# A change to a kernel

A Trainium2 kernel in Tile for eight cores. Each change is traced through the code before it is run; then its result is given, and at the end why.

## The inputs

From the reference program:

~~~python
kernel_name = 'mk_prb_d1_jaxref_r4_27c7b6'
~~~

The reference program's inputs, by name, type and shape, before any split over the cores:

~~~text
L0_attn_x: bfloat16 [4, 1024, 256]
L0_attn_W: bfloat16 [512, 256]
L0_ffn_Wq: bfloat16 [256, 256]
L0_ffn_Wk_c: bfloat16 [256, 64]
L0_ffn_Wv_c: bfloat16 [256, 64]
L0_ffn_Wk: bfloat16 [64, 256]
L0_ffn_Wv: bfloat16 [64, 256]
L0_ffn_Wo: bfloat16 [256, 256]
L0_ffn_W_shared_in: bfloat16 [256, 1024]
L0_ffn_W_shared_out: bfloat16 [512, 256]
L0_ffn_W1_shared: bfloat16 [256, 1024]
L0_ffn_W2_experts: bfloat16 [8, 512, 256]
L0_ffn_Wg_gate: bfloat16 [256, 2]
L0_ffn_We_gate: bfloat16 [256, 8]
L0_ffn_group_bias: bfloat16 [2]
L0_ffn_expert_bias: bfloat16 [8]
L0_ffn_norm1_w: bfloat16 [256]
L0_ffn_norm2_w: bfloat16 [256]
~~~

## The kernel

This version passes the check below. Parts that the changes do not touch are left out, as marked.

~~~python
import numpy as np
import concourse.bass as bass
import concourse.tile as tile
from concourse import mybir
BF = mybir.dt.bfloat16
HF = mybir.dt.float16
F32 = mybir.dt.float32
ALU = mybir.AluOpType
ACTF = mybir.ActivationFunctionType
AX = mybir.AxisListType
SHIFT2 = 30.0
LMIN, LMAX = 1e-30, 1e30
def input_shard_spec():
    return {"L0_attn_x": (("core_a", "core_b"), None, None)}
def _tables():
    inv = 1.0 / 10000.0 ** (np.arange(0, 16, 2, dtype=np.float64) / 16)
    pos = np.arange(1024, dtype=np.float64)
    ang = pos[:, None] * inv[None, :]
    sin, cos = np.sin(ang), np.cos(ang)
    c16 = np.repeat(cos, 2, axis=1).T
    sgn = np.where(np.arange(16) % 2 == 0, -1.0, 1.0)[:, None]
    s16 = np.repeat(sin, 2, axis=1).T * sgn
    tk, tq = [], []
    for h in range(2):
        own = np.concatenate([np.arange(128) + 128 * (2 * i + h) for i in range(4)])
        oth = np.concatenate([np.arange(128) + 128 * (2 * i + 1 - h) for i in range(4)])
        order = np.concatenate([own, oth])
        t = np.concatenate([c16[:, order], s16[:, order]], 0)
        tk.append(np.tile(t, (4, 1)))
        cs = np.stack([c16[:, own], s16[:, own]], 0) * 0.25
        tq.append(cs.reshape(2, 16, 4, 128).transpose(3, 2, 0, 1))
    tk = np.stack(tk).astype(np.float16)
    tq = np.stack(tq).astype(np.float16)
    k = np.arange(128)
    tri = (k[:, None] <= k[None, :]).astype(np.float16)
    msk = np.stack([np.stack([tri, np.full((128, 128), float(h))], 1) for h in range(2)]).astype(np.float16)
    return tk, tq, msk
def kernel(tc, ins, outs):
    nc = tc.nc
    out = outs[0]
    I = {k.replace("L0_", ""): v for k, v in ins.items()}
    tk_np, tq_np, msk_np = _tables()
    d_tk = nc.inline_tensor(tk_np, name="tabk")
    d_tq = nc.inline_tensor(tq_np, name="tabq")
    d_msk = nc.inline_tensor(msk_np, name="maskd")
    d_idh = nc.inline_tensor(np.eye(128, dtype=np.float16), name="ident16")
    d_idf = nc.inline_tensor(np.eye(128, dtype=np.float32), name="ident32")
    tl = (np.arange(4)[None, :] < np.arange(4)[:, None]).astype(np.float32)
    d_tl = nc.inline_tensor(np.broadcast_to(tl.reshape(1, 1, 16), (128, 2, 16)).copy(), name="trilow")
    from contextlib import ExitStack
    with ExitStack() as es:
        cst = es.enter_context(tc.sbuf_pool(name="cst", bufs=1))
        work = es.enter_context(tc.sbuf_pool(name="work", bufs=4))
        pp = es.enter_context(tc.sbuf_pool(name="pp", bufs=12))
        ps = es.enter_context(tc.psum_pool(name="ps", bufs=1))
        uid = [0]
        def at(off, shape, dt, nm):
            uid[0] += 1
            return ps.tile(shape, dt, offset=off, name=f"{nm}_{uid[0]}")
        def bank(b, shape, dt, nm):
            return at(2048 * b, shape, dt, nm)
        scr = cst.tile([128, 2], F32, name="scr")
        nc.vector.memset(scr[:], 1.0)
        nc.scalar.activation(scr[:, 0:1], scr[:, 0:1], ACTF.Sqrt)
        pid = nc.sync.partition_id()
        h = nc.sync.snap(pid % 2, min_val=0, max_val=1)
        ho = nc.sync.snap(1 - h, min_val=0, max_val=1)
        x = I["attn_x"][0].rearrange("(i t p) d -> t p i d", t=2, p=128)
        x_all = cst.tile([128, 8, 256], BF, name="x_all")
        nc.sync.dma_start(out=x_all[:, 0:4, :], in_=x[bass.ds(h, 1)].squeeze(0))
        nc.sync.dma_start(out=x_all[:, 4:8, :], in_=x[bass.ds(ho, 1)].squeeze(0))
        kp = lambda a: a.rearrange("(k p) c -> p k c", p=128)
        idh = cst.tile([128, 128], HF, name="idh")
        nc.scalar.dma_start(out=idh[:], in_=d_idh[:, :])
        wkvc = cst.tile([128, 2, 128], BF, name="wkvc")
        nc.scalar.dma_start(out=wkvc[:, :, 0:64], in_=kp(I["ffn_Wk_c"][:, :]))
        nc.scalar.dma_start(out=wkvc[:, :, 64:128], in_=kp(I["ffn_Wv_c"][:, :]))
        wk_n = cst.tile([64, 256], BF, name="wk_n")
        nc.scalar.dma_start(out=wk_n[:], in_=I["ffn_Wk"][:, :])
        wq = cst.tile([128, 2, 256], BF, name="wq")
        nc.scalar.dma_start(out=wq[:], in_=kp(I["ffn_Wq"][:, :]))
        tk = cst.tile([128, 1024], HF, name="tk")
        nc.sync.dma_start(out=tk[:], in_=d_tk[bass.ds(h, 1), :, :].squeeze(0))
        tq = cst.tile([128, 4, 2, 16], HF, name="tq")
        nc.sync.dma_start(out=tq[:], in_=d_tq[bass.ds(h, 1), :, :, :, :].squeeze(0))
        wv = cst.tile([128, 256], BF, name="wv")
        nc.vector.memset(wv[0:64, :], 0.0)
        nc.sync.dma_start(out=wv[64:128, :], in_=I["ffn_Wv"][:, :])
        msk = cst.tile([128, 2, 128], HF, name="msk")
        nc.sync.dma_start(out=msk[:], in_=d_msk[bass.ds(h, 1), :, :, :].squeeze(0))
        w_at = cst.tile([128, 4, 256], BF, name="w_at")
        nc.sync.dma_start(out=w_at[:], in_=kp(I["attn_W"][:, :]))
        wo = cst.tile([128, 4, 256], BF, name="wo")
        nc.gpsimd.memset(wo[:], 0.0)
        wo_d = I["ffn_Wo"][:, :].rearrange("(c j e) d -> j e c d", j=4, e=16)
        for j in range(4):
            nc.sync.dma_start(out=wo[32 * j:32 * j + 16, :, :], in_=wo_d[j])
        n1 = cst.tile([128, 256], BF, name="n1")
        nc.sync.dma_start(out=n1[:], in_=I["ffn_norm1_w"][:].partition_broadcast(128))
        n2 = cst.tile([128, 256], BF, name="n2")
        nc.sync.dma_start(out=n2[:], in_=I["ffn_norm2_w"][:].partition_broadcast(128))
        gw = cst.tile([128, 2, 10], BF, name="gw")
        nc.sync.dma_start(out=gw[:, :, 0:2], in_=kp(I["ffn_Wg_gate"][:, :]))
        nc.sync.dma_start(out=gw[:, :, 2:10], in_=kp(I["ffn_We_gate"][:, :]))
        gb = cst.tile([128, 10], BF, name="gb")
        nc.sync.dma_start(out=gb[:, 0:2], in_=I["ffn_group_bias"][:].partition_broadcast(128))
        nc.sync.dma_start(out=gb[:, 2:10], in_=I["ffn_expert_bias"][:].partition_broadcast(128))
        trl = cst.tile([128, 2, 16], F32, name="trl")
        nc.sync.dma_start(out=trl[:], in_=d_tl[:, :, :])
        win = cst.tile([128, 2, 2, 1024], BF, name="win")
        nc.sync.dma_start(out=win[:, :, 0, :], in_=kp(I["ffn_W_shared_in"][:, :]))
        nc.sync.dma_start(out=win[:, :, 1, :], in_=kp(I["ffn_W1_shared"][:, :]))
        wso = cst.tile([128, 4, 256], BF, name="wso")
        nc.sync.dma_start(out=wso[:], in_=kp(I["ffn_W_shared_out"][:, :]))
        w2 = cst.tile([128, 4, 8, 256], BF, name="w2")
        for e in range(8):
            nc.sync.dma_start(out=w2[:, :, e, :], in_=kp(I["ffn_W2_experts"][e]))
        V = cst.tile([128, 8, 16, 32], HF, name="V")
        nc.gpsimd.memset(V[:, :, :, 16:32].rearrange("p s h e -> p (s h) e"), 1.0)
        mh = cst.tile([128, 4], F32, name="mh")
        nc.gpsimd.memset(mh[:], -0.5)
        onesb = cst.tile([128, 1], BF, name="onesb")
        nc.vector.memset(onesb[:], 1.0)
        idb = cst.tile([128, 128], BF, name="idb")
        wkab = cst.tile([128, 16, 2, 16], BF, name="wkab")
        nc.vector.memset(wkab[64:128], 0.0)
        wkab_f = wkab[:].rearrange("p h t e -> p (h t e)")
        def prep():
            wk_v = wk_n[:].rearrange("p (h e) -> p h e", e=16)
            wk_s = wk_n[:].rearrange("p (h e t) -> p h e t", e=8, t=2)
            nc.gpsimd.tensor_copy(wkab[0:64, :, 0, :], wk_v)
            kd = wkab[0:64, :, 1, :].rearrange("p h (e t) -> p h e t", t=2)
            nc.gpsimd.tensor_copy(kd[:, :, :, 0], wk_s[:, :, :, 1])
            nc.gpsimd.tensor_copy(kd[:, :, :, 1], wk_s[:, :, :, 0])
            nc.gpsimd.tensor_copy(idb[:], idh[:])
            nc.gpsimd.tensor_scalar(n1s[:], n1[:], 16.0, None, op0=ALU.mult)
            nc.gpsimd.tensor_scalar(n2s[:], n2[:], 16.0, None, op0=ALU.mult)
        def rsqrt(o, i, eps, n):
            t = work.tile([128, n], F32, name=f"rt{n}")
            nc.gpsimd.tensor_scalar(t[:], i, eps, None, op0=ALU.add)
            nc.gpsimd.tensor_tensor(o, t[:], mh[:, 0:n], op=ALU.pow)
        xn = cst.tile([128, 8, 256], HF, name="xn")
        xnT = cst.tile([128, 2, 1024], HF, name="xnT")
        mv = cst.tile([128, 8, 2], F32, name="mv")
        sd = cst.tile([128, 8], F32, name="sd")
        rs = cst.tile([128, 8], F32, name="rs")
        nb = cst.tile([128, 8], F32, name="nb")
        kvcT = cst.tile([128, 1024], HF, name="kvcT")
        kT = [cst.tile([128, 1024], HF, name=f"kT{c}") for c in range(4)]
        qT = [cst.tile([128, 4, 128], HF, name=f"qT{t}") for t in range(4)]
        li1 = cst.tile([128, 4], F32, name="li1")
        linv = cst.tile([128, 17, 4], F32, name="linv")
        n1s = cst.tile([128, 256], F32, name="n1s")
        n2s = cst.tile([128, 256], F32, name="n2s")
        base = cst.tile([128, 4, 256], F32, name="base")
        w1T = cst.tile([128, 2, 256], BF, name="w1T")
        GT = cst.tile([128, 2, 512], HF, name="GT")
        oT1 = cst.tile([128, 2, 512], BF, name="oT1")
        P1 = [cst.tile([128, 2, (4 - j) * 128], BF, name=f"P1_{j}") for j in range(4)]
        res = cst.tile([128, 4, 256], BF, name="res")
        ons = [cst.tile([128, 4, 32], HF, name=f"on{i}") for i in range(4)]
        for o in ons:
            nc.gpsimd.memset(o[:], 0.0)
        every = [cst.tile([128, 8, 256], BF, name=f"every{i}") for i in range(4)]
        okall = cst.tile([128, 8, 1], F32, name="okall")
        ones32 = cst.tile([128, 1], F32, name="ones32")
        nc.vector.memset(ones32[:], 1.0)
        flag = cst.tile([1, 1], mybir.dt.int32, name="flag")
        ces = ExitStack()
        cc = ces.enter_context(tc.collective(replica_groups=[list(range(8))], shared_outs=[e[:] for e in every] + [okall[:]], sems=5))
        ov_out = out.rearrange("b (i h p) d -> i p b h d", h=2, p=128)
        PE, ACT, DVE, POOL = "pe", "act", "dve", "pool"
        nodes = {}
        H = {}
        def N(name, eng, dur, deps, fn, prio=50, bank=None, free=None):
            nodes[name] = dict(name=name, eng=eng, dur=dur, deps=list(deps), fn=fn, prio=prio, bank=bank, free=free, order=len(nodes))
        cw = lambda cols: 0.5 * cols + 20
        def f_nb():
            nc.vector.scalar_tensor_tensor(nb[:], mv[:, :, 0], -1.0, rs[:], op0=ALU.mult, op1=ALU.mult)
        def f_xn(s):
            if s == 7:
                nc.scalar.activation(xn[:, s, :], x_all[:, s, :], ACTF.Identity, bias=nb[:, s:s + 1], scale=rs[:, s:s + 1])
            else:
                nc.vector.tensor_scalar(xn[:, s, :], x_all[:, s, :], mv[:, s, 0:1], rs[:, s:s + 1], op0=ALU.subtract, op1=ALU.mult)
        def f_tr(g, k, off):
            tp = H["tr", g, k] = at(off, [128, 4, 128], HF, "tp")
            for j in range(4):
                nc.tensor.transpose(tp[:, j, :], xn[:, 4 * g + j, k * 128:(k + 1) * 128], idh[:])
        def f_trc(g, k):
            dst = xnT[:, k, 512 * g:512 * g + 512]
            src = H["tr", g, k][:].rearrange("p a b -> p (a b)")
            if k == 0:
                nc.vector.tensor_copy(dst, src)
            else:
                nc.scalar.copy(dst, src)
        def f_kvc(g, off):
            p = H["kvc", g] = at(off, [128, 512], F32, "kvp")
            for k in range(2):
                nc.tensor.matmul(p[:], lhsT=wkvc[:, k, :], rhs=xnT[:, k, 512 * g:512 * g + 512], start=(k == 0), stop=(k == 1))
        def f_kvcc(g):
            nc.scalar.copy(kvcT[:, 512 * g:512 * g + 512], H["kvc", g][:])
        def f_kp(c, g, off):
            p = H["kp", c, g] = at(off, [128, 512], F32, "kp")
            nc.tensor.matmul(p[:], lhsT=wkab_f[:, c * 128:(c + 1) * 128], rhs=kvcT[:, 512 * g:512 * g + 512], start=True, stop=True)
        def f_km(c, g):
            nc.vector.tensor_mul(kT[c][:, 512 * g:512 * g + 512], H["kp", c, g][:], tk[:, 512 * g:512 * g + 512])
        def f_qp(t, off):
            p = H["qp", t] = at(off, [128, 256], F32, "qp")
            for k in range(2):
                nc.tensor.matmul(p[:], lhsT=xnT[:, k, t * 128:(t + 1) * 128], rhs=wq[:, k, :], start=(k == 0), stop=(k == 1))
        def f_qm(t, i):
            p = H["qp", t]
            bc = tq[:, t, i, :].unsqueeze(1).to_broadcast([128, 16, 16])
            if i == 0:
                qc = H["qc", t] = work.tile([128, 16, 16], HF, name="qc")
                nc.vector.tensor_mul(qc[:], p[:].rearrange("p (h e) -> p h e", e=16), bc)
            else:
                qs = H["qs", t] = work.tile([128, 16, 16], HF, name="qs")
                v4 = lambda a: a.rearrange("p h (e t) -> p h e t", t=2)
                nc.vector.tensor_mul(v4(qs[:]), p[:].rearrange("p (h e t) -> p h e t", e=8, t=2)[:, :, :, ::-1], v4(bc))
        def f_qa(t):
            qr = H["qr", t] = work.tile([128, 16, 2, 16], HF, name="qr")
            b2 = lambda a: a[:].unsqueeze(2).to_broadcast([128, 16, 2, 16])
            nc.vector.tensor_add(qr[:], b2(H["qc", t]), b2(H["qs", t]))
        def f_qx(t, off):
            p = H["qx", t] = at(off, [128, 4, 128], HF, "qx")
            for c in range(4):
                nc.tensor.transpose(p[:, c, :], H["qr", t][:, 4 * c:4 * c + 4, :, :].rearrange("p h d e -> p (h d e)"), idh[:])
        def f_qe(t):
            nc.vector.tensor_copy(qT[t][:], H["qx", t][:])
        def f_vp(s2, off):
            p = H["vp", s2] = at(off, [128, 2, 256], F32, "vp")
            for j in range(2):
                s = 2 * s2 + j
                nc.tensor.matmul(p[:, j, :], lhsT=kvcT[:, s * 128:(s + 1) * 128], rhs=wv[:], start=True, stop=True)
        def f_vc(s2):
            o = V[:, 2 * s2:2 * s2 + 2, :, 0:16].rearrange("p s h e -> p (s h) e")
            i = H["vp", s2][:].rearrange("p s (h e) -> p (s h) e", e=16)
            if s2 < 2:
                nc.scalar.copy(o, i)
            else:
                nc.vector.tensor_copy(o, i)
        def f_g(m, off):
            p = H["g", m] = at(off, [128, 512], F32, "gp")
            for k in range(2):
                nc.tensor.matmul(p[:], lhsT=w_at[:, k, m * 128:(m + 1) * 128], rhs=xnT[:, k, 0:512], start=(k == 0), stop=(k == 1))
        def f_gc(m):
            nc.vector.tensor_copy(GT[:, m, :], H["g", m][:])
        def f_w(off):
            tp = H["w"] = at(off, [128, 2, 2, 128], BF, "wtp")
            for m in range(2):
                for e in range(2):
                    nc.tensor.transpose(tp[:, m, e, :], w_at[:, 2 + e, m * 128:(m + 1) * 128], idb[:])
        def f_wc():
            nc.vector.tensor_copy(w1T[:], H["w"][:].rearrange("p m a b -> p m (a b)"))
        def f_s1(j, off):
            W = (4 - j) * 128
            sc = H["s1", j] = at(off[0], [128, 2, 512], F32, "sc1")
            for o in range(2):
                s = j + 4 * o
                for k in range(2):
                    nc.tensor.matmul(sc[:, o, 0:W], lhsT=xnT[:, k, s * 128:(s + 1) * 128], rhs=GT[:, k, j * 128:512], start=(k == 0), stop=(k == 1))
        def f_e1(j):
            nc.scalar.activation(P1[j][:], H["s1", j][:, :, 0:(4 - j) * 128], ACTF.Exp)
        def f_mk(j):
            nc.gpsimd.tensor_mul(P1[j][:, :, 0:128], P1[j][:, :, 0:128], msk[:])
        def f_o(m, q, off):
            p = H["o", m, q] = at(off, [128, 256], F32, "op")
            jm = 2 * q + 2
            for j in range(jm):
                lo = max(j, 2 * q)
                for o in range(2):
                    nc.tensor.matmul(p[:, (lo - 2 * q) * 128:256], lhsT=xn[:, j + 4 * o, m * 128:(m + 1) * 128],
                                     rhs=P1[j][:, o, (lo - j) * 128:(2 * q + 2 - j) * 128],
                                     start=(j == 0 and o == 0), stop=(j == jm - 1 and o == 1))
        def f_oc(m, q):
            nc.vector.tensor_copy(oT1[:, m, 256 * q:256 * q + 256], H["o", m, q][:])
        def f_l(off):
            p = H["l"] = at(off, [128, 4], F32, "lp")
            for i in range(4):
                for j in range(i + 1):
                    for o in range(2):
                        nc.tensor.matmul(p[:, i:i + 1], lhsT=P1[j][:, o, (i - j) * 128:(i - j + 1) * 128], rhs=onesb[:],
                                         start=(j == 0 and o == 0), stop=(j == i and o == 1))
        def f_lc():
            nc.vector.reciprocal(linv[:, 16, :], H["l"][:])
        def f_f(i, off):
            p = H["f", i] = at(off, [128, 256], F32, "fp")
            for m in range(2):
                nc.tensor.matmul(p[:], lhsT=oT1[:, m, i * 128:(i + 1) * 128], rhs=w1T[:, m, :], start=(m == 0), stop=(m == 1))
        def f_fc(i):
            nc.vector.scalar_tensor_tensor(base[:, i, :], H["f", i][:], linv[:, 16, i:i + 1], xn[:, i, :], op0=ALU.mult, op1=ALU.add)
        def f_fx(i):
            nc.gpsimd.tensor_add(base[:, i, :], base[:, i, :], x_all[:, i, :])
# ... lines 295 to 307 left out
        def f_e(n, jp):
            P = H["P", n, jp] = pp.tile([128, 2, 512], BF, name="P")
            nc.scalar.activation(P[:], H["s", n, jp][:], ACTF.Exp, bias=-SHIFT2)
        def f_pv(g, part, off):
            b, c = divmod(g, 4)
            if part == 0:
                H["pv", g] = at(off, [128, 128], F32, "pv")
            pv = H["pv", g]
            for s in range(4 * part, 4 * part + 4):
                n, u = 2 * g + s // 4, s % 4
                for j in range(4):
                    nc.tensor.matmul(pv[32 * j:32 * j + 32, :], lhsT=V[:, s, 4 * c + j, :],
                                     rhs=H["P", n, j // 2][:, j % 2, u * 128:(u + 1) * 128], start=(s == 0), stop=(s == 7),
                                     tile_position=(0, 32 * j))
        def f_t1(g):
            t = H["t1", g] = work.tile([128, 4, 32], F32, name="ot")
            nc.vector.transpose(t[:].rearrange("p a e -> p (a e)"), H["pv", g][:])
        def f_t2(g, k):
            b, c = divmod(g, 4)
            t, on = H["t1", g], ons[g % 4]
            if k == 0:
                nc.vector.reciprocal(linv[:, g, :], t[:, :, 16])
            elif k == 1:
                nc.vector.tensor_mul(on[:, :, 0:16], t[:, :, 0:16], linv[:, g, :].unsqueeze(2).to_broadcast([128, 4, 16]))
            else:
                if c == 0:
                    H["onT", b] = work.tile([128, 4, 128], HF, name="onT")
                nc.vector.transpose(H["onT", b][:, c, :], on[:].rearrange("p a e -> p (a e)"))
        def f_sa(t, off):
            p = H["sa", t] = at(off, [128, 256], F32, "sa")
            for c in range(4):
                nc.tensor.matmul(p[:], lhsT=H["onT", t][:, c, :], rhs=wo[:, c, :], start=(c == 0), stop=(c == 3))
        def f_y(t):
            y = H["y", t] = work.tile([128, 256], F32, name="y")
            nc.vector.tensor_add(y[:], H["sa", t][:], xn[:, t, :])
        def f_ss(t, src):
            ss = H["ss", src, t] = work.tile([128, 1], F32, name=f"ss{src}")
            sq = work.tile([128, 256], F32, name="sq")
            a = H[src, t]
            nc.vector.scalar_tensor_tensor(sq[:], a[:], 1.0, a[:], op0=ALU.mult, op1=ALU.mult, accum_out=ss[:])
        def f_rm(t, src):
            rr = H["rr", src, t] = work.tile([128, 1], F32, name=f"rr{src}")
            rsqrt(rr[:], H["ss", src, t][:], 256e-6, 1)
        def f_x1(t):
            x1 = H["x1", t] = work.tile([128, 256], HF, name="x1")
            nc.vector.scalar_tensor_tensor(x1[:], H["y", t][:], H["rr", "y", t][:], n1s[:], op0=ALU.mult, op1=ALU.mult)
        def f_xt(t, off):
            tp = H["xt", t] = at(off, [128, 2, 128], HF, "tp3")
            for k in range(2):
                nc.tensor.transpose(tp[:, k, :], H["x1", t][:, k * 128:(k + 1) * 128], idh[:])
        def f_xc(t):
            x1T = H["x1T", t] = work.tile([128, 2, 128], HF, name="x1T")
            nc.vector.tensor_copy(x1T[:], H["xt", t][:])
        def f_ga(t, off):
            p = H["ga", t] = at(off, [128, 10], F32, "gp2")
            for k in range(2):
                nc.tensor.matmul(p[:], lhsT=H["x1T", t][:, k, :], rhs=gw[:, k, :], start=(k == 0), stop=(k == 1))
        g3 = lambda a: a.rearrange("p (g e) -> p g e", g=2)
        def f_gA(t, k):
            if k == 0:
                H["lg", t] = work.tile([128, 10], F32, name="lg")
                nc.vector.tensor_add(H["lg", t][:], H["ga", t][:], gb[:])
            elif k == 1:
                H["mg", t] = work.tile([128, 2], F32, name="mg")
                nc.vector.tensor_reduce(H["mg", t][:], g3(H["lg", t][:, 2:10]), axis=AX.X, op=ALU.max)
            else:
                ev = H["ev", t] = work.tile([128, 10], F32, name="ev")
                nc.vector.tensor_sub(g3(ev[:, 0:8]), g3(H["lg", t][:, 2:10]), H["mg", t][:].unsqueeze(2).to_broadcast([128, 2, 4]))
        def f_gP(t):
            lg = H["lg", t]
            gd = H["gd", t] = work.tile([128, 2], F32, name="gd")
            nc.gpsimd.tensor_sub(gd[:, 0:1], lg[:, 0:1], lg[:, 1:2])
            nc.gpsimd.tensor_sub(gd[:, 1:2], lg[:, 1:2], lg[:, 0:1])
            gs = H["gs", t] = work.tile([128, 2], F32, name="gs")
            nc.gpsimd.tensor_scalar(gs[:, 0:1], gd[:, 0:1], 0.0, None, op0=ALU.is_ge)
            nc.gpsimd.tensor_scalar(gs[:, 1:2], gd[:, 1:2], 0.0, None, op0=ALU.is_gt)
        def f_gB(t):
            gd = H["gd", t]
            nc.vector.tensor_scalar(H["ev", t][:, 8:10], gd[:], gd[:, 0:1], gd[:, 1:2], op0=ALU.min, op1=ALU.min)
        def f_gX(t):
            ex = H["gex", t] = work.tile([128, 10], F32, name="ex")
            nc.scalar.activation(ex[:], H["ev", t][:], ACTF.Exp)
        def f_gC(t, k):
# ... lines 391 to 393 left out
            if k == 0:
                H["c1", t] = work.tile([128, 2, 4, 4], F32, name="c1")
                nc.vector.tensor_tensor(H["c1", t][:], b, a, op=ALU.is_gt)
            elif k == 1:
                H["c2", t] = work.tile([128, 2, 16], F32, name="c2")
# ... lines 399 to 404 left out
            else:
                rk = H["rk", t] = work.tile([128, 8], F32, name="rk")
                nc.vector.tensor_reduce(g3(rk[:]), H["c1", t][:], axis=AX.X, op=ALU.add)
        def f_gD(t, k):
            ex = H["gex", t]
            if k == 0:
                H["es", t] = work.tile([128, 2], F32, name="es_")
                nc.vector.tensor_reduce(H["es", t][:], g3(ex[:, 0:8]), axis=AX.X, op=ALU.add)
            elif k == 1:
                H["dn", t] = work.tile([128, 2], F32, name="dn")
                nc.vector.scalar_tensor_tensor(H["dn", t][:], ex[:, 8:10], 1.0, H["es", t][:], op0=ALU.add, op1=ALU.mult)
            elif k == 2:
                H["dr", t] = work.tile([128, 2], F32, name="dr")
                nc.vector.reciprocal(H["dr", t][:], H["dn", t][:])
            elif k == 3:
                H["gq", t] = work.tile([128, 2], F32, name="gq")
                nc.vector.scalar_tensor_tensor(H["gq", t][:], H["gs", t][:], 0.5, H["dr", t][:], op0=ALU.mult, op1=ALU.mult)
            elif k == 4:
                we = H["wp", t] = work.tile([128, 8], F32, name="wp")
                nc.vector.scalar_tensor_tensor(we[:], H["rk", t][:], 1.5, ex[:, 0:8], op0=ALU.is_lt, op1=ALU.mult)
            else:
                we = H["we", t] = work.tile([128, 8], F32, name="we")
                nc.vector.tensor_mul(g3(we[:]), g3(H["wp", t][:]), H["gq", t][:].unsqueeze(2).to_broadcast([128, 2, 4]))
        def f_in(t, m, ab, part, off):
            if part == 0:
                H["in", t, m, ab] = at(off, [128, 4, 128], F32, "hp")
            p = H["in", t, m, ab]
            for i in (2 * part, 2 * part + 1):
                for k in range(2):
                    nc.tensor.matmul(p[:, i, :], lhsT=win[:, k, m, ab * 512 + i * 128: ab * 512 + (i + 1) * 128], rhs=H["x1T", t][:, k, :],
                                     start=(k == 0), stop=(k == 1))
        def f_ta(t, m):
            th = H["th", t, m] = work.tile([128, 4, 128], F32, name="th")
            nc.scalar.activation(th[:], H["in", t, m, 0][:], ACTF.Tanh, scale=0.5)
        def f_ha(t, m):
            sl = H["sl", t, m] = work.tile([128, 4, 128], HF, name="sl")
            nc.vector.scalar_tensor_tensor(sl[:], H["th", t, m][:], 1.0, H["in", t, m, 0][:], op0=ALU.add, op1=ALU.mult)
        def f_hb(t, m):
            hT = H["hT", t, m] = work.tile([128, 4, 128], HF, name=f"hT{m}")
            nc.vector.tensor_mul(hT[:], H["sl", t, m][:], H["in", t, m, 1][:])
        def f_so(t, part, off):
            if part == 0:
                H["so", t] = at(off, [128, 256], F32, "so")
            for i in (2 * part, 2 * part + 1):
                nc.tensor.matmul(H["so", t][:], lhsT=H["hT", t, 0][:, i, :], rhs=wso[:, i, :], start=(i == 0), stop=(i == 3))
        def f_soc(t):
            acc = H["acc", t] = work.tile([128, 256], F32, name="acc")
            nc.vector.scalar_tensor_tensor(acc[:], H["so", t][:], 0.5, H["x1", t][:], op0=ALU.mult, op1=ALU.add)
        def f_ex(t, e0, part, off):
            if part == 0:
                H["ex", t, e0] = at(off, [128, 256], F32, "ep")
            for i in (2 * part, 2 * part + 1):
                nc.tensor.matmul(H["ex", t, e0][:], lhsT=H["hT", t, 1][:, i, :], rhs=w2[:, i, e0, :], start=(i == 0), stop=(i == 3))
        def f_exc(t, e0):
            acc = H["acc", t]
            nc.vector.scalar_tensor_tensor(acc[:], H["ex", t, e0][:], H["we", t][:, e0:e0 + 1], acc[:], op0=ALU.mult, op1=ALU.add)
        def f_exa(t, e0):
            tm = H["exa", t, e0] = work.tile([128, 256], F32, name="exa")
            nc.scalar.activation(tm[:], H["ex", t, e0][:], ACTF.Identity, scale=H["we", t][:, e0:e0 + 1])
        def f_exs(t, i):
            a = H["exa", t, 1] if i == 0 else H["accb", t]
            if i == 0:
                H["accb", t] = work.tile([128, 256], F32, name="accb")
            nc.gpsimd.tensor_add(H["accb", t][:], a[:], H["exa", t, 2 * i + 3][:])
        def f_acs(t):
            nc.vector.tensor_add(H["acc", t][:], H["acc", t][:], H["accb", t][:])
        def f_an(t):
            H["an", t] = work.tile([128, 256], F32, name="an")
            nc.vector.tensor_mul(H["an", t][:], H["acc", t][:], n2s[:])
        def f_sq(t):
            H["sq2", t] = work.tile([128, 1], F32, name="sq2")
            nc.scalar.activation(H["sq2", t][:], H["ss", "acc", t][:], ACTF.Sqrt, bias=256e-6)
        def f_rq(t):
            H["rr", "acc", t] = work.tile([128, 1], F32, name="rracc")
            nc.vector.reciprocal(H["rr", "acc", t][:], H["sq2", t][:])
        def f_fr(t):
            nc.vector.scalar_tensor_tensor(res[:, t, :], H["an", t][:], H["rr", "acc", t][:], base[:, t, :], op0=ALU.mult, op1=ALU.add)
        def f_tl():
            nc.scalar.activation(scr[:, 0:1], scr[:, 0:1], ACTF.Sqrt)
        def f_r1(t):
            acc = H["acc", t]
            if t < 3:
                nc.gpsimd.tensor_scalar(acc[:], acc[:], H["rr", "acc", t][:], None, op0=ALU.mult)
                nc.gpsimd.tensor_mul(acc[:], acc[:], n2s[:])
                nc.gpsimd.tensor_add(res[:, t, :], acc[:], base[:, t, :])
                return
            nc.vector.scalar_tensor_tensor(acc[:], acc[:], H["rr", "acc", t][:], n2s[:], op0=ALU.mult, op1=ALU.mult)
            nc.vector.tensor_add(res[:, t, :], acc[:], base[:, t, :])
        def f_bc(t):
            inc = cc.remote_dma_broadcast_einops(every[t][:], res[:, t, :], remote_sem=cc.sems[t], repeat="R p f -> S p R f")
            cc.wait_inc(cc.sems[t], inc, acquire=[every[t][:]])
            for b in range(4):
                nc.sync.dma_start(out=ov_out[t, :, b], in_=every[t][:, 2 * b:2 * b + 2, :])
        def f_ck(k):
            lv = linv[:].rearrange("p a b -> p (a b)")
            if k == 0:
                H["ok"] = work.tile([128, 68], F32, name="ok")
                nc.vector.tensor_scalar(H["ok"][:], lv, LMIN, None, op0=ALU.is_ge)
            elif k == 1:
                H["ok2"] = work.tile([128, 68], F32, name="ok2")
                nc.vector.scalar_tensor_tensor(H["ok2"][:], lv, LMAX, H["ok"][:], op0=ALU.is_le, op1=ALU.mult)
            else:
                H["okp"] = work.tile([128, 1], F32, name="okp")
                nc.vector.tensor_reduce(H["okp"][:], H["ok2"][:], axis=AX.X, op=ALU.min)
        def f_cb():
            inc = cc.remote_dma_broadcast_einops(okall[:], H["okp"][:], remote_sem=cc.sems[4], repeat="R p f -> S p R f")
            cc.wait_inc(cc.sems[4], inc, acquire=[okall[:]])
        def f_cr():
            H["okm"] = work.tile([128, 1], F32, name="okm")
            nc.vector.tensor_reduce(H["okm"][:], okall[:].rearrange("p r f -> p (r f)"), axis=AX.X, op=ALU.min)
        def f_cm(off):
            H["okc"] = at(off, [1, 1], F32, "okc")
            nc.tensor.matmul(H["okc"][:], lhsT=H["okm"][:], rhs=ones32[:], start=True, stop=True)
        def f_cf():
            nc.vector.tensor_copy(flag[:], H["okc"][:])
# ... lines 520 to 555 left out
        for j in range(4):
            W = (4 - j) * 128
# ... lines 558 to 598 left out
            def two(name, fn, deps, prio, dur=256 + 20):
                N(name, PE, dur, deps, F(fn, 0), prio=prio, bank="misc")
                N(name + ("b",), PE, dur, [name], F(fn, 1), prio=min(prio, 4), bank=name)
# ... lines 602 to 645 left out
        def schedule(T0, verbose=False):
            HOP = 200.0
            def hop(a, b):
                if a == b:
                    return {PE: 0.0, ACT: 60.0, DVE: 127.0, POOL: 92.0}[a]
                return {PE: 149.0, ACT: 170.0, DVE: 160.0, POOL: 155.0}[a] if b != PE else 197.0
            T = dict(T0)
# ... lines 653 to 663 left out
            def avail(k):
                early = tail[0] or k[0] in ("tr", "kvc", "vp") or (k[0] in ("qp", "qx", "kp") and k[1] == 0)
                return [(v, bb) for bb, v in misc.items() if bb not in own and (early or bb >= 6)]
# ... lines 667 to 754 left out
        with tc.manual_schedule(engines={mybir.EngineType.PE, mybir.EngineType.Activation, mybir.EngineType.DVE, mybir.EngineType.Pool}):
            aggr = []
            for s in (0, 1, 2, 3, 4, 5, 6):
                st = work.tile([128, 6], F32, name="st")
# ... lines 759 to 764 left out
            junk = cst.tile([128, 256], HF, name="junk")
            asum = cst.tile([128, 2, 2], F32, name="asum")
# ... lines 767 to 781 left out
        with tc.If(okv < 128):
            fb_off = [0]
            def nb_():
                fb_off[0] = (fb_off[0] + 1) % 4
                return 2048 * (4 + fb_off[0])
            fb_pair = [0]
            def np_():
                fb_pair[0] ^= 1
                return 4096 * fb_pair[0]
# ... lines 791 to 793 left out
            mk = work.tile([128, 2, 128], F32, name="y")
            mneg = work.tile([128, 2, 128], F32, name="sq")
            nc.vector.tensor_copy(mk[:], mkp[:])
            nc.vector.tensor_scalar(mneg[:], mk[:], 1.0, 1e30, op0=ALU.subtract, op1=ALU.mult)
            sm = cst.tile([128, 2, 512], F32, name="fsm")
            def row_exp(src, W):
                mx = work.tile([128, 1], F32, name="mx")
                nc.vector.tensor_reduce(mx[:], src, axis=AX.XY, op=ALU.max)
                nm = work.tile([128, 1], F32, name="nm")
                nc.vector.tensor_scalar(nm[:], mx[:], -1.0, None, op0=ALU.mult)
                P = pp.tile([128, 2, 512], BF, name="P")
                l = work.tile([128, 1], F32, name="fl")
                nc.scalar.activation(P[:, :, 0:W], src, ACTF.Exp, bias=nm[:], accum_out=l[:])
                PT = pp.tile([128, 2, 512], BF, name="P")
# ... lines 808 to 813 left out
            def fb_tile(t):
                onp = work.tile([128, 4, 4, 32], HF, name="sl")
                nc.vector.memset(onp[:], 0.0)
                for c in range(4):
                    for j in range(4):
# ... lines 819 to 822 left out
                        PT, _ = row_exp(sc[:], 512)
# ... lines 824 to 826 left out
                        li = work.tile([128, 1], F32, name="fli")
# ... lines 828 to 832 left out
                H["onT", t] = work.tile([128, 4, 128], HF, name="onT")
                nc.vector.tensor_copy(H["onT", t][:], tp[:])
                W = (t + 1) * 128
# ... lines 836 to 903 left out
~~~

## The check

Each version is built for the chip and then run in the instruction-level simulator with its race detector on. The run must end, and the outputs must be finite and agree with the reference within bounds. A version can fail by a data race, a semaphore race, a deadlock, NaN or inf, wrong values, a read of memory that it has not written, or a refusal by the build. The simulator fills memory that was never written with NaN and refuses most reads of bytes that still belong to an earlier tile. Tile gives a tile its slot at its first write; tiles of one tag take their slots in the order in which the code first writes them, while other ready work may be reordered; a deadlock over slots is found when the kernel is built.

## Change 1, to the kernel above

~~~diff
--- before.py
+++ after.py
@@ -8,7 +8,7 @@
 ALU = mybir.AluOpType
 ACTF = mybir.ActivationFunctionType
 AX = mybir.AxisListType
-SHIFT2 = 30.0
+SHIFT2 = 92.0
 LMIN, LMAX = 1e-30, 1e30
 def input_shard_spec():
     return {"L0_attn_x": (("core_a", "core_b"), None, None)}
~~~

### Trace

1. The diff has one hunk. `SHIFT2 = 30.0` becomes `SHIFT2 = 92.0`. In the printed lines it is read only in `f_e`: `nc.scalar.activation(P[:], H["s", n, jp][:], ACTF.Exp, bias=-SHIFT2)`. Tiles of tag `P` (pool `pp`, [128, 2, 512] BF) get smaller values. No shape, bank, offset, semaphore, tag or index changes.

2. Legality: is -92.0 a legal bias? It is a float constant in the same operand place as -30.0, and ACTIVATE takes scale and bias as immediates or per-partition operands. In `f_sq`, `bias=256e-6` is another arbitrary constant. No new form of operand appears.

3. Exact effect: exp(s - 92) = exp(s - 30) * exp(-62), and exp(-62) is about 1.2e-27. Column 16 of each V head block is 1.0 from `nc.gpsimd.memset(V[:, :, :, 16:32]...`. Row 16 of each head's 32-row block of `pv` is therefore the sum l, and `f_t2` divides by it: `reciprocal(linv[:, g, :], t[:, :, 16])`. In exact arithmetic the factor cancels, so only the range matters.

4. Range for scores near 0: exp(-92) is about 1.1e-40. That is below the smallest normal fp32 or bf16 (1.18e-38) and above the smallest bf16 subnormal (9.2e-41). `f_pv` sums s = 0 to 7, 128 keys each, so 1024 keys: l is about 1e-37 and `linv` about 1e37, under 3.4e38. With moderate positive scores l is larger: a maximum of 10 gives at least exp(-82), or 2.4e-36.

5. Can `linv` become inf? That needs l below about 2.9e-39. In the subnormal model of step 4, a term rounds to zero in bf16 only below about 4.6e-41, that is s < -0.9. A row needs nearly all its 1024 scores below that. Mixed-sign scores make this unlikely. If the Exp or a matmul flushed subnormals, small scores could give l = 0, `linv` = inf and 0 * inf = NaN in `on`. The Trainium skill does not say how subnormal results of Exp are treated in the simulator. This stays open as a risk.

6. Is the main path accurate? With subnormal P, bf16 keeps hardly any mantissa: terms near 1e-40 are 1 or 2 steps of 9.2e-41. If scores are small, the probabilities are badly quantised and `sa`, `x1`, the gates and `res` go wrong. Does that reach the output?

7. The guard: `f_ck` tests `lv >= LMIN`, then `lv <= LMAX` with LMAX = 1e30, then takes the minimum over all 68 entries. With `linv` near 1e37 the second test gives 0. Inf also fails `is_le`. The minimum goes by `f_cb` to all eight cores, `f_cr` takes the minimum over ranks, and `f_cm` sums 128 partitions with `ones32`. The flag is below 128, so `tc.If(okv < 128)` is taken. The same gathered values reach every core, so all cores branch alike.

8. Where the guard does not fire, every l is at least 1e-30, so each row's sum is dominated by terms far above the subnormal range. Terms lost below 1e-40 are at most 1e-10 of it. The main path is accurate there. The two cases meet with no bad gap.

9. Does the fallback depend on the shift? `row_exp` takes the row maximum, uses `bias=nm[:]`, and sums with `accum_out=l[:]`. Its largest term is 1, so l lies from 1 to 1024. `SHIFT2` does not appear. `fb_tile` rebuilds `onT` and resumes the layer; parts of `fb_tile` and `row_exp`, and the ending, are left out.

10. Slots in the fallback: `mk` under tag `y` is [128, 2, 128] F32, 1024 bytes a partition, equal to `y` [128, 256]. `sl` as [128, 4, 4, 32] HF is 1024 bytes, equal to [128, 4, 128] HF. The block was already built with the kernel, so slot cycles and space are the same; only its execution is new. Its PSUM offsets, `2048 * (4 + fb_off)` and `4096 * fb_pair`, use banks 4 to 7 and 0 to 3, so the two rings do not overlap.

11. Stores: `f_bc` has already written `out` from `every`. A fallback rewriting it must be ordered after that; those lines are not printed. No printed line shows a fault.

12. Weighing: build, banks and semaphores are unchanged. The change probably drives `linv` past 1e30 and moves the result to the row-maximum path, which does not use the shift. The riskiest access is the first execution of the fallback, closed in the printed part by the `f_ck` test and the `row_exp` maximum. The main remaining danger is a flushed l giving inf or NaN on the way; second comes a fault in the unprinted fallback lines. A pass is the likelier forecast.

Verdict before the run: it passes the check (chance of passing: 62 in 100).

### Result

The version passed the check.

## Why change 1 passed

A near version produced NaN or inf:

~~~text
concourse.bass_interp.WorkerFailure: Worker process crashed during simulation: 1 (exit code 1), 2 (exit code 1), 3 (exit code 1), 4 (exit code 1), 5 (exit code 1), 6 (exit code 1), 7 (exit code 1), 8 (exit code 1)
Worker 1 raised bass_rust.NonfiniteError: linv_191 has 8192 nonfinite elements, 100%
(The other workers' errors are in this exception's `raised`, and on stderr.)
~~~

From that version to this one:

~~~diff
--- before.py
+++ after.py
@@ -9,5 +9,5 @@
 ACTF = mybir.ActivationFunctionType
 AX = mybir.AxisListType
-SHIFT2 = 200.0
+SHIFT2 = 92.0
 LMIN, LMAX = 1e-30, 1e30
 def input_shard_spec():
~~~

In exact arithmetic softmax does not change when every score is shifted by one constant, so only range could break it: the row sum l, and the terms of P, which lose mantissa when they are subnormal (step 6). The place is `nc.vector.reciprocal(linv[:, g, :], t[:, :, 16])`.

With `bias=-SHIFT2` at -92, a score near 0 gives about 1.1e-40, a bf16 subnormal. The 1024 keys sum to about 1.1e-37, whose reciprocal, about 9e36, is finite. The pass shows that every `linv` read stayed finite.

At 200 the same score gives about 1.4e-87, which is zero in fp32 and bf16. Then l is 0 and its reciprocal is inf. The message says `linv_191 has 8192 nonfinite elements, 100%`. That count fits the read `linv[:, g, :].unsqueeze(2).to_broadcast([128, 4, 16])`, since 128 * 4 * 16 = 8192. The run stops there, before the guard can act on inf. The deciding rule, no nonfinite operand, comes from the message.

A finite `linv` above `LMAX = 1e30` is handled by `is_le` in `f_ck`, which lowers the flag and leads to `tc.If(okv < 128)`. There `row_exp` uses the row maximum and no `SHIFT2`. Whether this run took that branch is not shown; for scores near 0 it is likely.

The trace in hindsight. Steps 4, 5 and 7 decided it: l near 1e-37 for scores near 0 and larger with positive scores, a finite reciprocal, and a guard leading to a path without the shift. These numbers recount correctly.

Step 8 is false as a total: "Terms lost below 1e-40 are at most 1e-10 of it". That is the bound per term; 1023 such terms reach about 1e-7, which still leaves the path accurate.

For these inputs the pass answers step 5's risk in the simulator: l stayed large enough for `linv` to be finite. The scores are not printed, so the pass alone does not show how Exp or the matmuls treat subnormals, and the chip was not run.

Step 7's "Inf also fails `is_le`" is true of the comparison but is no protection here: the near version stopped when an instruction read the inf.

Steps 9 and 11 rested on left-out lines, and step 7 on the unprinted load of `okv`.

To carry over. When a fixed softmax shift grows, work out the smallest row sum and its reciprocal against the dtype limits; a later range guard rescues a finite out-of-range value, but in this simulator not an inf that an instruction reads first.
